# A change to a kernel

A Trainium2 kernel in raw Bass. Each change is traced through the code before it is run; then its result is given, and at the end why.

## The inputs

From the reference program:

~~~python
kernel_name = 'mk_cond_seq_d4_seqx_r4_8f9353'
~~~

The reference program's inputs, by name, type and shape:

~~~text
x: float32 [8, 512, 256]
cond_2048: float32 [8, 512]
itok_S_0_1023: int32 [512]
mask_BxSx1_fk1: float32 [8, 512, 1]
mask_BxS_ff1: float32 [8, 512]
L0_cond_ln_w: float32 [256]
L0_cond_ln_b: float32 [256]
L0_cond_Wq: float32 [256, 256]
L0_cond_bq: float32 [256]
L0_cond_Wk: float32 [256, 256]
L0_cond_bk: float32 [256]
L0_cond_Wv: float32 [256, 256]
L0_cond_bv: float32 [256]
L0_cond_W_emb: float32 [512, 512]
L0_cond_b_emb: float32 [512]
L0_cond_ln2_w: float32 [256]
L0_cond_ln2_b: float32 [256]
L0_cond_W_out: float32 [256, 256]
L0_cond_b_out: float32 [256]
L1_cond_ln_g: float32 [256]
L1_cond_ln_b: float32 [256]
L1_cond_ada_w: float32 [768, 512]
L1_cond_ada_b: float32 [768]
L1_cond_in_proj_w: float32 [1024, 256]
L1_cond_conv_w: float32 [512, 4]
L1_cond_conv_b: float32 [512]
L1_cond_x_proj_w: float32 [96, 512]
L1_cond_dt_proj_w: float32 [512, 64]
L1_cond_dt_proj_b: float32 [512]
L1_cond_A_log: float32 [512, 16]
L1_cond_D_param: float32 [512]
L1_cond_out_proj_w: float32 [256, 512]
L2_cond_norm_w: float32 [256]
L2_cond_norm_b: float32 [256]
L2_cond_q_w: float32 [256, 256]
L2_cond_q_b: float32 [256]
L2_cond_k_w: float32 [256, 256]
L2_cond_k_b: float32 [256]
L2_cond_v_w: float32 [256, 256]
L2_cond_v_b: float32 [256]
L2_cond_emb_w: float32 [512, 512]
L2_cond_emb_b: float32 [512]
L2_cond_sb_norm_w: float32 [256]
L2_cond_sb_norm_b: float32 [256]
L2_cond_out_w: float32 [256, 256]
L2_cond_out_b: float32 [256]
L3_cond_W_ada: float32 [512, 768]
L3_cond_b_ada: float32 [768]
L3_cond_gamma: float32 [256]
L3_cond_beta: float32 [256]
L3_cond_W_in: float32 [256, 1024]
L3_cond_conv_w: float32 [512, 1, 4]
L3_cond_conv_b: float32 [512]
L3_cond_W_xp: float32 [512, 96]
L3_cond_W_dt: float32 [64, 512]
L3_cond_b_dt: float32 [512]
L3_cond_A_log: float32 [512, 16]
L3_cond_D_param: float32 [512]
L3_cond_W_out: float32 [512, 256]
~~~

## The kernel

This version passes the check below. Parts that the changes do not touch are left out, as marked.

~~~python
from contextlib import ExitStack
import numpy as np
import concourse.bass as bass
from concourse import mybir
F32 = mybir.dt.float32
I32 = mybir.dt.int32
BF16 = mybir.dt.bfloat16
ALU = mybir.AluOpType
ACT = mybir.ActivationFunctionType
AX = mybir.AxisListType
P = 128
B, T, D = 8, 512, 256
TB = T // P
DH = D // P
# ... lines 15 to 20 left out
DI = 512
JB = DI // P
N = 16
R = 64
XD = R + 2 * N
# ... lines 26 to 40 left out
NVEC = _at
# ... lines 42 to 45 left out
def vec(tile, name):
    a, n = VEC_LAYOUT[name]
    return tile[:, a:a + n]
class Chain:
    def __init__(self, eng, sem, per, b):
        self.eng, self.sem, self.per, self.base, self.n = eng, sem, per, b * per, 0
# ... lines 52 to 69 left out
def linear_attention(nc, io, keep):
    with ExitStack() as ctx:
        sb = lambda name, shape: ctx.enter_context(nc.sbuf_tensor("l0_" + name, shape, F32))
        sems = Semaphores(nc, ctx)
        sem = lambda name: sems("l0_" + name)
        pb = lambda name: ctx.enter_context(nc.psum_tensor("l0_" + name, [P, 2, T], F32))
        vecs, ident, ones, eps, coef = (keep[k] for k in ("vecs", "ident", "ones", "eps", "coef"))
# ... lines 77 to 88 left out
        x_in = sb("x_in", [P, 2, TB, D])
        xn = sb("xn", [P, TB, D])
        xnT = sb("xnT", [P, DH, T])
        stats, moments, rstd = sb("stats", [P, TB, 6]), sb("moments", [P, TB, 2]), sb("rstd", [P, TB])
# ... lines 93 to 105 left out
        w_in, x_ld, heads_ok, stored = sem("w_in"), [sem("x_ld_even"), sem("x_ld_odd")], sem("heads_ok"), keep["x1_stored"]
        moments_ok, rstd_ok, xn_ok, xn_tr, xnT_ok = sem("moments"), sem("rstd"), sem("xn"), sem("xn_tr"), sem("xnT")
# ... lines 108 to 139 left out
        with nc.Block("layer0") as block:
# ... lines 141 to 204 left out
            def _(dve):
# ... lines 206 to 225 left out
                def coefs(chain, name):
                    l = STYLE.index(name)
                    two = "2" if name in ("L0", "L2") else ""
                    bias, sbias = vec(vecs, name + "_scale_b"), vec(vecs, name + "_shift_b")
# ... lines 230 to 327 left out
            def _(act):
# ... lines 329 to 340 left out
                def silu(b):
                    act.wait_ge(yn_tr, b + 1)
                    for h in range(DH):
                        last = act.activation(hT[:, h, :], ps_t[:, h, :], ACT.Silu, scale=coef[:, 0, 0, h, bass.ds(b, 1)],
                                              bias=coef[:, 0, 1, h, bass.ds(b, 1)])
                    last.then_inc(hT_ok, 1)
                    act.preload_act_table_set(EXP_LN)
                def body(b, p, has_prev, has_next):
# ... lines 349 to 351 left out
                    for h in range(DH):
                        last = act.activation(xnT[:, h, :], ps_t[:, h, :], ACT.Identity, scale=vec(vecs, "L0_ln_w")[:, h:h + 1],
                                              bias=vec(vecs, "L0_ln_b")[:, h:h + 1])
# ... lines 355 to 392 left out
            def _(pe):
# ... lines 394 to 409 left out
                def cond_turn(name):
                    for part in range(2 * DH):
                        first = part if name in ("L0", "L2") else (part + DH) % (2 * DH)
                        last = pe.transpose(turned_bank(name)[:, part * B:(part + 1) * B],
                                            cond_rows[:, STYLE.index(name), first * P:(first + 1) * P], ident[0:B, 0:B])
                    return last
                def transposed(src):
                    for h in range(DH):
                        for t in range(TB):
                            last = pe.transpose(ps_t[:, h, t * P:(t + 1) * P], src[:, t, h * P:(h + 1) * P], ident[:])
                    return last
                def project(bank, src, weight, bias):
                    for a in range(2):
                        pe.matmul(bank[:, a, :].rearrange("p (i d) -> p i d", d=D), ones_b[0:3, :], bias, start=True, stop=False, skip_group_check=True)
                        for i in range(2):
                            t = 2 * a + i
                            for k in range(DH):
                                last = pe.matmul(bank[:, a, i * D:(i + 1) * D], src[:, k, t * P:(t + 1) * P], weight[:, k, :], start=False,
                                                 stop=(k == DH - 1), skip_group_check=True)
# ... lines 429 to 435 left out
                def body(b, p, has_prev, has_next):
                    pe.wait_ge(xn_ok, b + 1)
                    transposed(xn).then_inc(xn_tr, 1)
                    if not has_prev:
                        pe.wait_ge(silu_done, 1)
                        cond_project("L0")
                        pe.wait_ge(w_in, 32)
# ... lines 443 to 460 left out
                    for t in range(TB):
                        for h in range(DH):
                            last = pe.transpose(ps_t[:].rearrange("p a (k d) -> p (a k) d", d=D)[:, t, h * P:(h + 1) * P],
                                                k_exp[:, h, t * P:(t + 1) * P], ident[:])
# ... lines 465 to 493 left out
                pe.wait_ge(cond_out, 5)
                for name in ("L1", "L2", "L3"):
                    last = cond_turn(name)
                last.then_inc(cond_tr, 1)
                turn_y(B - 1)
# ... lines 499 to 507 stand in the diff
C_LOADS = N // C_GROUP
OUT_PARTS = TB // 2
PREP_V = 1 + JB * (TAPS - 1)
def dbu_slot(s):
    return s % DBU_RING
def dbu_back(s):
    if s >= DBU_RING:
# ... lines 515 to 528 stand in the diff
    li = STYLE.index(L)
    with ExitStack() as ctx:
        sb = lambda name, shape, dt=F32: ctx.enter_context(nc.sbuf_tensor(pre + name, shape, dt))
        sems = Semaphores(nc, ctx)
        sem = lambda name: sems(pre + name)
        vecs, ident, eps, coef = (keep[k] for k in ("vecs", "ident", "eps", "coef"))
        w_in, w_x, w_dt, w_out = sb("w_in", [P, DH, 2 * DI]), sb("w_x", [P, JB, XD]), sb("w_dt", [R, DI]), sb("w_out", [P, JB, D])
        gate = sb("gate", [P, 2, D])
        a_neg = sb("a_neg", [P, JB * N])
        x_in = sb("x_in", [P, TB, D])
        stats, moments, rstd = sb("stats", [P, TB, 6]), sb("moments", [P, TB, 2]), sb("rstd", [P, TB])
# ... lines 540 to 547 stand in the diff
        duT = sb("duT", [P, 2, TB, DI])
        b_tok = sb("b_tok", [P, 2, TB, N])
# ... lines 550 to 558 stand in the diff
        x_loads = TB if gathered else 1
        res_steps = OUT_PARTS
        idx = idx_x = y_rows = None
        if gathered:
            idx = sb("idx", [P, TB], I32)
            idx_x = sb("idx_x", [P, TB], I32)
            y_rows = og[:].rearrange("p a k d -> p (a k) d")
        ps_y = ctx.enter_context(nc.psum_tensor(pre + "ps_y", [P, JB, T], F32))
        ps_dbu = ctx.enter_context(nc.psum_tensor(pre + "ps_dbu", [P, DBU_RING, T], F32))
        misc = ctx.enter_context(nc.psum_tensor(pre + "misc", [P, T], F32))
        w_ld, a_exp_ok, pad_ok, x_ld, idx_ld, idx_ok = sem("w_ld"), sem("a_exp"), sem("pad"), sem("x_ld"), sem("idx_ld"), sem("idx_ok")
        mom_ok, rstd_ok, xn_ok, xn_tr, mod_ok = sem("mom"), sem("rstd"), sem("xn"), sem("xn_tr"), sem("mod")
        in_mm, xc_ok, conv_ok, z_ok, u_ok, xd_mm, xd_ok, b_tr, b_ok = (
            sem("in_mm"), sem("xc"), sem("conv"), sem("z"), sem("u"), sem("xd_mm"), sem("xd"), sem("b_tr"), sem("b"))
# ... lines 573 to 584 stand in the diff
        def first(b):
            return isinstance(b, int) and b == 0
        def early(b):
            return isinstance(b, int) and b < 2
        def bank(b, use, i=0):
            if not first(b):
                return misc[:]
            if use in ("x", "dt", "du"):
# ... lines 593 to 600 stand in the diff
            with eng.Fori(0, 2) as two:
                body(two * 2 + 1, 1, True, True, True)
                body(two * 2 + 2, 0, True, True, True)
            body(B - 3, (B - 3) % 2, True, True, True)
            body(B - 2, (B - 2) % 2, True, True, False)
            body(B - 1, (B - 1) % 2, True, False, False)
        passed_v, passed_p = sem("passed_v"), sem("passed_p")
        with nc.Block(f"layer{layer}") as block:
            @block.sync
            def _(sp):
# ... lines 611 to 613 left out
                def load_x(b):
                    if not gathered:
                        if not first(b):
                            sp.wait_ge(xn_tr, b * DH)
                        sp.dma_start(x_in[:], rows_of(src, b)).then_inc(x_ld, 16)
                def c_out(b, p):
                    sp.wait_ge(xd_ok, b + 1)
                    sp.dma_start(io["c_rows"][p, :, :], x_dbl[R + N:XD, p, :]).then_inc(c_st, 16)
                def c_load(b, p, g):
                    if not (g < 2 and first(b)):
                        sp.wait_ge(hc_ok, b * UNITS + (g - 1) * C_GROUP * JB + CREDIT)
# ... lines 625 to 627 left out
                def gate_load(b, p):
                    if not early(b):
                        sp.wait_ge(og_ok, b * OUT_PARTS - OUT_PARTS)
                    sp.dma_start(gate[:, p, :], io["gates"][(0 if layer == 1 else 1), bass.ds(b, 1), :].to_broadcast([P, D])).then_inc(gate_ld, 16)
                def res_load(b):
                    sp.wait_ge(stored, b * 16 + 16)
                    sp.dma_start(res[:], rows_of(src, b)).then_inc(res_ld, 16)
                def out(b):
                    sp.wait_ge(res_ok, b * res_steps + res_steps + CREDIT)
                    sp.dma_start(rows_of(dst, b), res[:]).then_inc(stored, 16)
                def body(b, p, has_post, has_prep, has_far):
                    if has_post:
# ... lines 640 to 644 left out
                    if has_prep:
# ... lines 646 to 648 left out
                    if has_post:
                        if gathered:
                            for tp in range(OUT_PARTS):
                                y_store(b - 1, 1 - p, tp)
                        out(b - 1)
                    if has_prep:
                        c_load(b + 1, 1 - p, 1)
                    gate_load(b, p)
                def y_store(b, p, tp):
                    sp.wait_ge(og_ok, b * OUT_PARTS + tp + 1)
                    sp.dma_start(y_dram[p][tp * 2 * P:(tp + 1) * 2 * P, :].rearrange("(k p) d -> p k d", p=P), og[:, tp, :, :]).then_inc(y_st, 16)
                sp.sem_inc(stored, 16)
                sp.sem_inc(y_st, 16)
                load_x(0)
                for tile, name in ((w_in, "w_in"), (w_x, "w_x"), (w_dt, "w_dt"), (w_out, "w_out")):
                    sp.dma_start(tile[:], io[f"{L}_{name}"]).then_inc(w_ld, 16)
# ... lines 665 to 671 left out
                if gathered:
                    for tp in range(OUT_PARTS):
# ... lines 674 to 677 left out
            def _(act):
                act.preload_act_table_set(EXP_LN)
                act.activation(a_neg[:], vec(vecs, L + "_A_log"), ACT.Exp).then_inc(a_exp_ok, 1)
                act.wait_ge(a_ok, 1)
                def ln_rstd(b):
                    act.wait_ge(mom_ok, b + 1)
# ... lines 684 to 722 stand in the diff
                def softplus_log(b, j):
                    act.wait_ge(dt_exp, b * JB + j + 1)
                    act.activation(work[:, j, :], work[:, j, :], ACT.Ln, bias=1.0).then_inc(ln_ok, 1)
                def du_tok(b, p, t):
                    act.wait_ge(duT_tr, b * TB + t + 1)
# ... lines 728 to 742 stand in the diff
                def body(b, p, has_post, has_prep, has_far):
                    act.wait_ge(duT_ok, b * TB + TB)
                    act.wait_ge(b_ok, b + 1)
                    act.wait_ge(dbu_ok, b * UNITS - JB + CREDIT)
                    for t in range(TB):
                        last = scale_rows(p, 0, t)
                    last.then_inc(dub_ok, 1)
                    act.wait_ge(dt_ok, b * JB + JB)
                    for s in range(UNITS):
                        n, j = s // JB, s % JB
                        act.wait_ge(scan_ok, b * UNITS + s + 1 - DA_RING + CREDIT)
                        act.activation(dA[:, s % DA_RING, :], dt[:, p, j, :], ACT.Exp, scale=a_neg[:, j * N + n:j * N + n + 1]).then_inc(da_ok, 1)
                        if n + 1 < N:
                            if j == 0:
                                act.wait_ge(dbu_ok, b * UNITS + n * JB + CREDIT)
# ... lines 758 to 779 stand in the diff
                        dve.bn_stats(stats[:, t, :], x_in[:, t, :])
                def ln_stats(b):
                    for t in range(TB // 2, TB):
                        last = dve.bn_stats(stats[:, t, :], x_in[:, t, :])
                    last.then_inc(prep_v, 1)
                    dve.wait_ge(prep_v, b * PREP_V + 1)
                    dve.sem_inc(passed_v, 1)
# ... lines 787 to 795 stand in the diff
                        dve.wait_ge(xc_ok, b * JB + j + 1)
                        if j == 0 and not first(b):
                            dve.wait_ge(dt_ok, b * JB)
                        dve.tensor_scalar(work[:, j, :], conv_in[:, j, 0:T], vecs[:, wcol:wcol + 1],
                                          vec(vecs, L + "_conv_b")[:, j:j + 1], ALU.mult, ALU.add).then_inc(prep_v, 1)
                    else:
                        dve.wait_ge(prep_v, b * PREP_V + 1 + j * (TAPS - 1) + k)
                        dve.scalar_tensor_tensor(work[:, j, :], conv_in[:, j, k:k + T], vecs[:, wcol + k:wcol + k + 1], work[:, j, :],
                                                 ALU.mult, ALU.add).then_inc(prep_v if k < TAPS - 1 else conv_ok, 1)
# ... lines 805 to 824 stand in the diff
                    if tp == 0:
                        dve.wait_ge(gate_ld, b * 16 + 16)
                    dve.tensor_tensor(og[:, tp, :, :], misc[:].rearrange("p (k d) -> p k d", d=D),
                                      gate[:, p:p + 1, :].to_broadcast([P, 2, D]), ALU.mult).then_inc(og_ok, 1)
# ... lines 829 to 841 stand in the diff
                        if has_post:
# ... lines 843 to 864 stand in the diff
            def _(pool):
                pool.sem_inc(hc_ok, CREDIT)
                pool.sem_inc(res_ok, CREDIT)
                if gathered:
                    pool.wait_ge(idx_ld, 32)
                def next_rows(b):
                    pool.wait_ge(xn_tr, b * DH)
                    pool.sem_inc(passed_p, 1)
                    pool.tensor_scalar(idx_x[:], idx_x[:], float(T), None, ALU.add).then_inc(idx_ok, 1)
                def gather_x(b, t):
                    if t == 0 and not first(b):
                        pool.wait_ge(idx_ok, b)
                        pool.sem_inc(passed_p, 1)
# ... lines 878 to 884 stand in the diff
                        pool.wait_ge(res_ld, b * 16 + 16)
                    pool.tensor_tensor(res[:, 2 * tp:2 * tp + 2, :], res[:, 2 * tp:2 * tp + 2, :], og[:, tp, :, :], ALU.add).then_inc(res_ok, 1)
                def gather_y(b, p, t):
                    if t == 0:
                        pool.wait_ge(y_st, b * OUT_PARTS * 16 + OUT_PARTS * 16 + 16)
                        pool.wait_ge(res_ok, b * OUT_PARTS + CREDIT)
                        pool.sem_inc(passed_p, 1)
                    pool.indirect_dma_start(y_rows[:, t, :], None, y_dram[p], bass.IndirectOffsetOnAxis(ap=idx[:, t:t + 1], axis=0)).then_inc(yr_ld, 16)
                def residual_rows(b, tp):
# ... lines 894 to 896 left out
                    pool.tensor_tensor(res[:, 2 * tp:2 * tp + 2, :], res[:, 2 * tp:2 * tp + 2, :], y_rows[:, 2 * tp:2 * tp + 2, :], ALU.add).then_inc(res_ok, 1)
                def body(b, p, has_post, has_prep, has_far):
                    for s in range(UNITS):
# ... lines 900 to 902 left out
                        if gathered and has_post:
                            if s in (56, 57, 58, 59): gather_y(b - 1, 1 - p, s - 56)
                            if s in (62, 63): residual_rows(b - 1, s - 62)
                        if has_post:
                            if not gathered and s in (51, 54): residual(b - 1, (s - 51) // 3)
                        n, j = s // JB, s % JB
                        if s % (C_GROUP * JB) == 0:
                            g = n // C_GROUP
# ... lines 911 to 917 stand in the diff
                    next_rows(1)
                    for t in range(TB):
# ... lines 920 to 925 stand in the diff
                        gather_y(B - 1, (B - 1) % 2, t)
                    for tp in range(OUT_PARTS):
                        residual_rows(B - 1, tp)
                else:
                    for tp in range(OUT_PARTS):
                        residual(B - 1, tp)
# ... lines 932 to 938 stand in the diff
                    if first(b):
                        pass
# ... lines 941 to 970 stand in the diff
                    pe.wait_ge(xd_ok, b + 1)
                    for t in range(TB):
                        last = pe.transpose(misc[:, t * XD:(t + 1) * XD], x_dbl[:, p, t * P:(t + 1) * P], ident[0:XD, 0:XD])
                    last.then_inc(b_tr, 1)
                def dt_proj(b, p, j):
                    if first(b):
                        pass
# ... lines 978 to 984 stand in the diff
                    if first(b):
                        pass
                    elif t:
                        pe.wait_ge(duT_ok, b * TB + t)
# ... lines 989 to 995 stand in the diff
                def out_proj(b, t):
                    tp, i = t // 2, t % 2
                    if i:
# ... lines 999 to 1013 stand in the diff
                    if i:
                        last.then_inc(out_mm, 1)
                def prep_step(s, b, p, after_post):
# ... lines 1017 to 1061 stand in the diff
                            prep_step(s, b + 1, 1 - p, has_post)
                for s in range(UNITS):
# ... lines 1064 to 1070 stand in the diff
PAIRS = H2 // 2
GROUPS = 4
GH = H2 // GROUPS
GU = 2 * TB
V_COLS = P // GH
# ... lines 1076 to 1083 left out
def softmax_attention(nc, io, keep):
    with ExitStack() as ctx:
        sb = lambda name, shape, dt=F32: ctx.enter_context(nc.sbuf_tensor("l2_" + name, shape, dt))
        sems = Semaphores(nc, ctx)
        sem = lambda name: sems("l2_" + name)
        vecs, ident, ones, eps, coef = (keep[k] for k in ("vecs", "ident", "ones", "eps", "coef"))
# ... lines 1090 to 1095 left out
        x_in = sb("x_in", [P, TB, D])
        xnT = sb("xnT", [P, DH, T])
        stats, moments, rstd = sb("stats", [P, TB, 6]), sb("moments", [P, TB, 2]), sb("rstd", [P, TB])
# ... lines 1099 to 1114 left out
        ps_y = ctx.enter_context(nc.psum_tensor("l2_ps_y", [P, T], F32))
        ps_x, ps_s, ps_o = (ctx.enter_context(nc.psum_tensor("l2_" + name, [P, T], F32)) for name in ("ps_x", "ps_s", "ps_o"))
        halves = (ps_o, ps_x)
        rows_ld, split_ok, row_stack_ld, ones_ok = sem("rows_ld"), sem("split"), sem("row_stack_ld"), sem("ones")
        w_ld, fill_ok, mask_ok, mask_p1, mask_p2, mask_p3, mask_st = (
            sem("w_ld"), sem("fill"), sem("mask"), sem("mask_p1"), sem("mask_p2"), sem("mask_p3"), sem("mask_st"))
        x_ld, mom_ok, rstd_ok, xn_ok, xn_tr, xnT_ok = sem("x_ld"), sem("mom"), sem("rstd"), sem("xn"), sem("xn_tr"), sem("xnT")
        qk_mm, p1_ok, rest_ok, p2_ok, p3_ok, parts_st, stack_ld = (
            sem("qk_mm"), sem("p1"), sem("rest"), sem("p2"), sem("p3"), sem("parts_st"), sem("stack_ld"))
        v_mm, v_ok = sem("v_mm"), sem("v")
        s_mm, smax_ok, m_tr, m1_ok, mr_ok, m2p_ok, m3_ok, exp_mm, exp_ok, pv_ok, yt_ok, y_tr, y_ok, inv_ok = (
            sem("s_mm"), sem("smax"), sem("m_tr"), sem("m1"), sem("mr"), sem("m2p"), sem("m3"), sem("exp_mm"), sem("exp"), sem("pv"),
            sem("yt"), sem("y_tr"), sem("y"), sem("inv"))
        m_ld = [sem(f"m_ld{g}") for g in range(GROUPS)]
        st2_ok, mom2_ok, rstd2_ok, yn_ok, yn_tr, hT_ok, o_mm, res_ld, res_ok, stored = (
            sem("st2"), sem("mom2"), sem("rstd2"), sem("yn"), sem("yn_tr"), sem("hT"), sem("o_mm"), sem("res_ld"), sem("res"), sem("stored"))
        st_ok, ln_a, ln_b, passed = sem("st"), sem("ln_a"), sem("ln_b"), sem("passed")
# ... lines 1132 to 1138 left out
        def first(b):
            return isinstance(b, int) and b == 0
        def early(b):
            return isinstance(b, int) and b < 2
# ... lines 1143 to 1152 left out
        with nc.Block("layer2") as block:
            @block.sync
            def _(sp):
                sp.sem_inc(stored, 16)
# ... lines 1157 to 1232 left out
            def _(dve):
# ... lines 1234 to 1244 left out
                def ln_apply(b):
                    dve.wait_ge(rstd_ok, b + 1)
                    for t in range(TB):
                        last = dve.tensor_scalar(x_in[:, t, :], x_in[:, t, :], moments[:, t, 0:1], rstd[:, t:t + 1], ALU.subtract, ALU.mult)
                    last.then_inc(xn_ok, 1)
                def split(b, i, g):
                    n = b * 2 * DH + i * DH + g + 1
                    bias = vec(vecs, "L2_q_bias" if i == 0 else "L2_k_bias")[:, g:g + 1]
# ... lines 1253 to 1389 left out
            def _(act):
# ... lines 1391 to 1397 left out
                def xnT_half(b, h):
                    act.wait_ge(xn_tr, b * DH + h + 1)
                    act.activation(xnT[:, h, :], halves[h][:], ACT.Identity, scale=vec(vecs, "L2_ln_w")[:, h:h + 1],
                                   bias=vec(vecs, "L2_ln_b")[:, h:h + 1]).then_inc(xnT_ok, 1)
# ... lines 1402 to 1406 left out
                def v_part(b, p, h):
# ... lines 1408 to 1410 left out
                    for t in (2 * h, 2 * h + 1):
                        last = act.activation(v[:, p, t, :, 0:W2], halves[h][:, (t % 2) * D:(t % 2 + 1) * D].rearrange("p (h c) -> p h c", c=W2), ACT.Copy,
                                              scale=mask_t[:, bass.ds(b, 1), t])
                    last.then_inc(v_ok, 1)
                def silu_half(b, h):
                    act.wait_ge(yn_tr, b * DH + h + 1)
                    act.activation(hT[:, h, :], halves[h][:], ACT.Silu, scale=coef[:, 2, 0, h, bass.ds(b, 1)],
                                   bias=coef[:, 2, 1, h, bass.ds(b, 1)]).then_inc(hT_ok, 1)
# ... lines 1419 to 1608 left out
def build(nc, io):
    with ExitStack() as ctx:
        sb = lambda name, shape: ctx.enter_context(nc.sbuf_tensor(name, shape, F32))
        keep = {
            "vecs": sb("vecs", [P, NVEC]),
            "ident": sb("ident", [P, P]),
# ... lines 1615 to 1617 left out
            "x1_stored": [ctx.enter_context(nc.semaphore(f"x1_stored_{p}")) for p in ("even", "odd")],
# ... lines 1619 to 1628 left out
def _layout(i):
    f = {k: np.asarray(v) for k, v in i.items()}
    vecs = np.zeros((P, NVEC), np.float32)
# ... lines 1632 to 1697 left out
~~~

## The check

Each version is built for the chip and then run in the instruction-level simulator with its race detector on. The run must end, and the outputs must be finite and agree with the reference within bounds. A version can fail by a data race, a semaphore race, a deadlock, NaN or inf, wrong values, a read of memory that it has not written, or a refusal by the build. The simulator fills memory that was never written with NaN and refuses most reads of bytes that still belong to an earlier tile. The race detector takes semaphore waits and drains, with what follows from them, as order. Queue order serves between TensorE's matmuls and transposes, except in the row-tile case below; on another engine it does not order a compute instruction's write after an earlier compute instruction's read, whatever the distance. It also counts as data races, when nothing orders them, two engines on one PSUM bank and 32-partition quadrant, reads included; two matmuls from different row tiles of one tiling mode into one bank and quadrant; and two Pool instructions in which different Q7 cores both read or both write the same 16 partitions, the cores being counted from each operand's start partition. A wait on an engine's compute instruction covers its earlier compute instructions. Most reads of SBUF or PSUM bytes last written under another tensor's name are refused, padding included.

## Change 1, to the kernel above

~~~diff
--- before.py
+++ after.py
@@ -499,9 +499,8 @@
                 project_out(B - 1)
         sems.clear("layer0_clear")
 UNITS = N * JB
-DA_RING, DBU_RING = 8, 3
-PAIRED = UNITS // 2
-ADD_LAG, SUM_LAG = 3, 7
+DA_RING, DBU_RING, H_RING = 8, 3, 16
+SUM_LAG = 9
 EXP_LN = "natural_log_exp_and_others"
 CREDIT = 8
 C_GROUP = 4
@@ -515,14 +514,7 @@
         return DBU_RING
     return next(d for d in range(1, UNITS + 1) if d > s and dbu_slot(s - d + UNITS) == dbu_slot(s))
 def h_slot(s):
-    n, j = s // JB, s % JB
-    return 2 * JB + j if n % 2 else n // 2 % 2 * JB + j
-def pair_of(s):
-    return s // (2 * JB) * JB + s % JB, s - JB
-DIRECT = JB - 1
-ADDED = PAIRED - N // 2
-def adds_before(q):
-    return q // JB * (JB - 1) + min(q % JB, DIRECT)
+    return s % H_RING
 def mamba(nc, io, keep, layer, src, dst, gathered):
     pre = f"l{layer}_"
     L = f"L{layer}"
@@ -540,8 +532,8 @@
         modT = sb("modT", [P, DH, T])
         conv_in = sb("conv_in", [P, JB, T + TAPS - 1])
         work = sb("work", [P, JB, T])
-        u = sb("u", [P, 2, JB, T])
-        z = sb("z", [P, 2, JB, T])
+        u = sb("u", [P, JB, T])
+        z = sb("z", [P, 2, TB, DI])
         x_dbl = sb("x_dbl", [XD, 2, T])
         dt_in = conv_in[:, :, TAPS - 1:]
         dt = sb("dt", [P, 2, JB, T])
@@ -550,9 +542,7 @@
         c_all = sb("c_all", [P, 2, C_GROUP, T])
         dub = sb("dub", [P, 2, TB, DI])
         dA = sb("dA", [P, DA_RING, T])
-        diag_d = sb("diag_d", [P, JB, P])
-        shift = sb("shift", [P, TB])
-        h = sb("h", [P, 3 * JB, T])
+        h = sb("h", [P, H_RING, T])
         y = sb("y", [P, JB, T])
         og = sb("og", [P, 2, 2, D])
         res = sb("res", [P, TB, D])
@@ -573,12 +563,13 @@
         dt_mm, dti_ok, ln_ok, dt_ok, du_ok, duT_tr, duT_ok = (
             sem("dt_mm"), sem("dti"), sem("ln"), sem("dt"), sem("du"), sem("duT_tr"), sem("duT"))
         c_st, c_ld = sem("c_st"), [sem("c_ld0"), sem("c_ld1")]
-        dub_ok, da_ok, dbu_ok, scan_ok, hc_ok, add_ok, sum_ok = (
-            sem("dub"), sem("da"), sem("dbu"), sem("scan"), sem("hc"), sem("add"), sem("sum"))
+        dub_ok, da_ok, dbu_ok, scan_ok, hc_ok, sum_ok = (
+            sem("dub"), sem("da"), sem("dbu"), sem("scan"), sem("hc"), sem("sum"))
+        z_mm, zs_ok, skip_ok, y_tr, yd_ok = sem("z_mm"), sem("zs"), sem("skip"), sem("y_tr"), sem("yd")
         y_ok, out_mm, og_ok, res_ld, res_ok, stored, y_st, yr_ld = (
             sem("y"), sem("out_mm"), sem("og"), sem("res_ld"), sem("res"), sem("stored"), sem("y_st"), sem("yr_ld"))
-        gate_ld, prep_v, ln_step, dt_exp, a_ok, shift_ok, diag_ok = (
-            sem("gate_ld"), sem("prep_v"), sem("ln_step"), sem("dt_exp"), sem("a_ok"), sem("shift"), sem("diag_d"))
+        gate_ld, prep_v, ln_step, dt_exp, a_ok, dtr_ok = (
+            sem("gate_ld"), sem("prep_v"), sem("ln_step"), sem("dt_exp"), sem("a_ok"), sem("dtr"))
         def rows_of(ap, b):
             return ap[bass.ds(b * T, T), :].rearrange("(k p) d -> p k d", p=P)
         y_dram = (io["y_even"], io["y_odd"])
@@ -593,8 +584,6 @@
                 return ps_y[:, i, :]
             if use == "xn":
                 return ps_dbu[:, i, :]
-            if use == "z":
-                return (ps_dbu[:, 2, :], misc[:], ps_dbu[:, 0, :], ps_dbu[:, 1, :])[i]
             return ps_dbu[:, 2, :] if use == "xd" else misc[:]
         def batches(eng, body):
             body(0, 0, False, True, True)
@@ -684,39 +673,38 @@
                     act.activation(rstd[:], moments[:, :, 1], ACT.Ln, bias=eps[:]).then_inc(ln_step, 1)
                     act.wait_ge(ln_step, b + 1)
                     act.activation(rstd[:], rstd[:], ACT.Exp, scale=-0.5).then_inc(rstd_ok, 1)
-                def ln_apply(b):
-                    act.wait_ge(shift_ok, b + 1)
-                    for t in range(TB):
-                        last = act.activation(x_in[:, t, :], x_in[:, t, :], ACT.Identity, scale=rstd[:, t:t + 1], bias=shift[:, t:t + 1])
-                    last.then_inc(xn_ok, 1)
                 def mod(b, half):
                     act.wait_ge(xn_tr, b * DH + half + 1)
                     act.activation(modT[:, half, :], bank(b, "xn", half), ACT.Identity, scale=coef[:, li, 0, half, bass.ds(b, 1)],
                                    bias=coef[:, li, 1, half, bass.ds(b, 1)]).then_inc(mod_ok, 1)
                 def x_part(b, j):
-                    act.wait_ge(in_mm, b * 2 * JB + 2 * j + 1)
+                    act.wait_ge(in_mm, b * JB + j + 1)
                     act.activation(conv_in[:, j, TAPS - 1:], bank(b, "x", j), ACT.Copy).then_inc(xc_ok, 1)
-                def z_part(b, p, j):
-                    act.wait_ge(in_mm, b * 2 * JB + 2 * j + 2)
-                    if j == 0:
+                def z_part(b, p, t):
+                    act.wait_ge(z_mm, b * TB + t + 1)
+                    if t == 0:
                         if not early(b):
                             act.wait_ge(y_ok, b * JB - JB)
-                    act.activation(z[:, p, j, :], bank(b, "z", j), ACT.Copy).then_inc(z_ok, 1)
-                def silus(b, p):
+                    act.activation(z[:, p, t, :], misc[:], ACT.Copy).then_inc(z_ok, 1)
+                def silu_u(b):
                     act.wait_ge(conv_ok, b * JB + JB)
-                    act.activation(u[:, p, :, :], work[:], ACT.Silu).then_inc(u_ok, 1)
-                    act.wait_ge(z_ok, b * JB + JB)
-                    act.activation(z[:, p, :, :], z[:, p, :, :], ACT.Silu).then_inc(u_ok, 1)
-                    act.preload_act_table_set(EXP_LN)
+                    if not first(b):
+                        act.wait_ge(sum_ok, b * UNITS - UNITS + JB + H_RING)
+                    act.activation(u[:], work[:], ACT.Silu).then_inc(u_ok, 1)
+                def silu_z(b, p):
+                    act.wait_ge(z_ok, b * TB + TB)
+                    act.activation(z[:, p, :, :], z[:, p, :, :], ACT.Silu).then_inc(zs_ok, 1)
+                def turned(b, j):
+                    act.wait_ge(y_tr, b * JB + j + 1)
+                    act.activation(y[:, j, :], misc[:], ACT.Copy).then_inc(yd_ok, 1)
                 def xd(b, p):
                     act.wait_ge(xd_mm, b + 1)
                     if not early(b):
                         act.wait_ge(c_st, b * 16 - 16)
                     act.activation(x_dbl[:, p, :], bank(b, "xd")[0:XD, :], ACT.Copy).then_inc(xd_ok, 1)
-                def dt_raw(b, j):
-                    act.wait_ge(dt_mm, b * JB + j + 1)
-                    act.activation(dt_in[:, j, :], bank(b, "dt", j), ACT.Identity, bias=vec(vecs, L + "_dt_b")[:, j:j + 1])
-                    act.activation(work[:, j, :], bank(b, "dt", j), ACT.Abs, bias=vec(vecs, L + "_dt_b")[:, j:j + 1]).then_inc(dti_ok, 1)
+                def softplus_abs(b, j):
+                    act.wait_ge(dtr_ok, b * JB + j + 1)
+                    act.activation(work[:, j, :], dt_in[:, j, :], ACT.Abs).then_inc(dti_ok, 1)
                 def softplus_exp(b, j):
                     act.wait_ge(dti_ok, b * JB + j + 1)
                     act.activation(work[:, j, :], work[:, j, :], ACT.Exp, scale=-1.0).then_inc(dt_exp, 1)
@@ -728,15 +716,12 @@
                     act.activation(duT[:, p, t, :], bank(b, "du", t), ACT.Copy).then_inc(duT_ok, 1)
                 def prep_step(s, b, p):
                     if s == 3: ln_rstd(b)
-                    if s == 6: ln_apply(b)
                     if s in (10, 12): mod(b, (s - 10) // 2)
                     if s in (14, 18, 22, 26): x_part(b, (s - 14) // 4)
-                    if s in (16, 20, 24, 28): z_part(b, p, (s - 16) // 4)
-                    if s == 32: silus(b, p)
                     if s == 36: xd(b, p)
-                    if s in (40, 42, 44, 46): dt_raw(b, (s - 40) // 2)
-                    if s in (41, 43, 45, 47): softplus_exp(b, (s - 41) // 2)
-                    if s in (42, 44, 46, 48): softplus_log(b, (s - 42) // 2)
+                    if s in (43, 45, 47, 49): softplus_abs(b, (s - 43) // 2)
+                    if s in (44, 46, 48, 50): softplus_exp(b, (s - 44) // 2)
+                    if s in (45, 47, 49, 51): softplus_log(b, (s - 45) // 2)
                     if s in (57, 59, 61, 63): du_tok(b, p, (s - 57) // 2)
                 def scale_rows(p, n, t):
                     return act.activation(dub[:, n % 2, t, :], duT[:, p, t, :], ACT.Copy, scale=b_tok[:, p, t, n:n + 1])
@@ -758,22 +743,30 @@
                             last = scale_rows(p, n + 1, j)
                             if j == TB - 1:
                                 last.then_inc(dub_ok, 1)
+                        if s in (1, 3, 5, 7): z_part(b, p, s // 2)
+                        if has_post and s in (16, 20, 24, 28): turned(b - 1, (s - 16) // 4)
+                        if s == 32:
+                            if has_prep:
+                                silu_u(b + 1)
+                            silu_z(b, p)
+                            act.preload_act_table_set(EXP_LN)
                         if has_prep:
                             prep_step(s, b + 1, 1 - p)
                 for s in range(UNITS):
+                    if s == 32:
+                        silu_u(0)
+                        act.preload_act_table_set(EXP_LN)
                     prep_step(s, 0, 0)
                 batches(act, body)
+                for j in range(JB):
+                    turned(B - 1, j)
             @block.vector
             def _(dve):
                 dve.memset(conv_in[:, :, 0:TAPS - 1], 0.0).then_inc(pad_ok, 1)
                 dve.sem_inc(scan_ok, CREDIT)
-                dve.sem_inc(add_ok, CREDIT)
                 dve.wait_ge(pad_ok, 1)
                 dve.wait_ge(a_exp_ok, 1)
                 dve.tensor_scalar(a_neg[:], a_neg[:], -1.0, None, ALU.mult).then_inc(a_ok, 1)
-                for j in range(JB):
-                    last = dve.tensor_scalar(diag_d[:, j, :], ident[:], vec(vecs, L + "_D")[:, j:j + 1], None, ALU.mult)
-                last.then_inc(diag_ok, 1)
                 def ln_stats_half(b):
                     dve.wait_ge(x_ld, (b + 1) * 16 * x_loads)
                     for t in range(TB // 2):
@@ -787,9 +780,13 @@
                     for t in range(TB):
                         last = dve.bn_aggr(moments[:, t, :], stats[:, t, :])
                     last.then_inc(mom_ok, 1)
-                def ln_shift(b):
-                    dve.wait_ge(rstd_ok, b + 1)
-                    dve.scalar_tensor_tensor(shift[:], moments[:, :, 0], -1.0, rstd[:], ALU.mult, ALU.mult).then_inc(shift_ok, 1)
+                def ln_apply(b, part):
+                    if part == 0:
+                        dve.wait_ge(rstd_ok, b + 1)
+                    for t in (2 * part, 2 * part + 1):
+                        last = dve.tensor_scalar(x_in[:, t, :], x_in[:, t, :], moments[:, t, 0:1], rstd[:, t:t + 1], ALU.subtract, ALU.mult)
+                    if part:
+                        last.then_inc(xn_ok, 1)
                 def tap(b, j, k):
                     wcol = VEC_LAYOUT[L + "_conv_w"][0] + j * TAPS
                     if k == 0:
@@ -805,20 +802,19 @@
                 def b_copy(b, p):
                     dve.wait_ge(b_tr, b + 1)
                     dve.tensor_copy(b_tok[:, p, :, :], misc[:, 0:TB * XD].rearrange("p (t c) -> p t c", c=XD)[:, :, R:R + N]).then_inc(b_ok, 1)
+                def dt_raw(b, j):
+                    dve.wait_ge(dt_mm, b * JB + j + 1)
+                    dve.tensor_scalar(dt_in[:, j, :], bank(b, "dt", j), vec(vecs, L + "_dt_b")[:, j:j + 1], None, ALU.add).then_inc(dtr_ok, 1)
                 def softplus_sum(b, p, j):
                     dve.wait_ge(ln_ok, b * JB + j + 1)
                     dve.scalar_tensor_tensor(dt[:, p, j, :], dt_in[:, j, :], 0.0, work[:, j, :], ALU.max, ALU.add).then_inc(dt_ok, 1)
                 def y_gate(b, p, j):
-                    dve.wait_ge(sum_ok, b * PAIRED + PAIRED - JB + j + 1 + CREDIT)
+                    dve.wait_ge(sum_ok, b * UNITS + UNITS - JB + j + 1 + H_RING)
                     if j == 0:
                         dve.wait_ge(out_mm, b * OUT_PARTS + 1)
-                        dve.wait_ge(u_ok, b * 2 + 2)
-                    dve.tensor_tensor(y[:, j, :], ps_y[:, j, :], z[:, p, j, :], ALU.mult).then_inc(y_ok, 1)
-                def add_states(b, s):
-                    if s // JB % 2 and s % JB != DIRECT:
-                        q, s0 = pair_of(s)
-                        dve.wait_ge(hc_ok, b * UNITS + s + 1 + CREDIT)
-                        dve.tensor_tensor(h[:, h_slot(s0), :], h[:, h_slot(s0), :], h[:, h_slot(s), :], ALU.add).then_inc(add_ok, 1)
+                        dve.wait_ge(zs_ok, b + 1)
+                    dve.tensor_tensor(y[:, j, :].rearrange("p (t c) -> p t c", c=P), ps_y[:, j, :].rearrange("p (t c) -> p t c", c=P),
+                                      z[:, p, :, j * P:(j + 1) * P], ALU.mult).then_inc(y_ok, 1)
                 def out_gate(b, p, tp):
                     dve.wait_ge(out_mm, b * OUT_PARTS + tp + 2)
                     dve.wait_ge(res_ok, b * res_steps + CREDIT)
@@ -829,13 +825,12 @@
                 def prep_step(s, b, p):
                     if s == 0: ln_stats_half(b)
                     if s == 1: ln_stats(b)
-                    if s == 4: ln_shift(b)
+                    if s in (4, 5): ln_apply(b, s - 4)
                     if 15 <= s < 15 + JB * TAPS: tap(b, (s - 15) // TAPS, (s - 15) % TAPS)
                     if s == 37: b_copy(b, p)
-                    if s in (44, 46, 48, 50): softplus_sum(b, p, (s - 44) // 2)
+                    if s in (40, 42, 44, 46): dt_raw(b, (s - 40) // 2)
+                    if s in (46, 48, 50, 52): softplus_sum(b, p, (s - 46) // 2)
                 def post_step(s, b, p):
-                    if s < ADD_LAG: add_states(b, UNITS - ADD_LAG + s)
-                    if s in (4, 5, 6, 7): y_gate(b, p, s - 4)
                     if s in (49, 52): out_gate(b, p, (s - 49) // 3)
                 def body(b, p, has_post, has_prep, has_far):
                     for s in range(UNITS):
@@ -843,22 +838,18 @@
                             post_step(s, b - 1, 1 - p)
                         dve.wait_ge(da_ok, b * UNITS + s + 1)
                         dve.wait_ge(dbu_ok, b * UNITS + s + 1 + CREDIT)
-                        if s // JB % 2 and s % JB == DIRECT:
-                            dve.wait_ge(sum_ok, b * PAIRED + pair_of(s)[0] - JB + 1 + CREDIT)
-                        elif s // JB % 2:
-                            dve.wait_ge(add_ok, b * ADDED + adds_before(pair_of(s)[0]) - (JB - 1) + 1 + CREDIT)
-                        else:
-                            dve.wait_ge(sum_ok, b * PAIRED + pair_of(s + JB)[0] - 2 * JB + 1 + CREDIT)
+                        dve.wait_ge(sum_ok, b * UNITS + s + 1)
                         dve.tensor_tensor_scan(h[:, h_slot(s), :], dA[:, s % DA_RING, :], ps_dbu[:, dbu_slot(s), :],
                                                0.0, ALU.mult, ALU.add).then_inc(scan_ok, 1)
-                        if s >= ADD_LAG:
-                            add_states(b, s - ADD_LAG)
+                        if has_post and s in (5, 6, 7, 8): y_gate(b - 1, 1 - p, s - 5)
                         if has_prep:
                             prep_step(s, b + 1, 1 - p)
                 for s in range(UNITS):
                     prep_step(s, 0, 0)
                 dve.wait_ge(w_ld, 16 * 4)
                 batches(dve, body)
+                for j in range(JB):
+                    y_gate(B - 1, (B - 1) % 2, j)
                 for s in range(UNITS):
                     post_step(s, B - 1, (B - 1) % 2)
             @block.gpsimd
@@ -878,7 +869,12 @@
                     pool.indirect_dma_start(x_in[:, t, :], None, src[:, :], bass.IndirectOffsetOnAxis(ap=idx_x[:, t:t + 1], axis=0)).then_inc(x_ld, 16)
                 def dt_u(b, p, j):
                     pool.wait_ge(dt_ok, b * JB + j + 1)
-                    pool.tensor_tensor(dt_in[:, j, :], dt[:, p, j, :], u[:, p, j, :], ALU.mult).then_inc(du_ok, 1)
+                    pool.tensor_tensor(dt_in[:, j, :], dt[:, p, j, :], u[:, j, :], ALU.mult).then_inc(du_ok, 1)
+                def skip_term(b, j):
+                    pool.wait_ge(xd_mm, b + 1)
+                    pool.wait_ge(du_ok, b * JB + j + 1)
+                    pool.sem_inc(passed_p, 1)
+                    pool.tensor_scalar(u[:, j, :], u[:, j, :], vec(vecs, L + "_D")[:, j:j + 1], None, ALU.mult).then_inc(skip_ok, 1)
                 def residual(b, tp):
                     pool.wait_ge(og_ok, b * OUT_PARTS + tp + 1)
                     if tp == 0:
@@ -911,7 +907,8 @@
                             pool.wait_ge(c_ld[g % 2], b * 32 + (g // 2) * 16 + 16)
                         pool.wait_ge(scan_ok, b * UNITS + s + 1 + CREDIT)
                         pool.tensor_tensor(h[:, h_slot(s), :], h[:, h_slot(s), :], c_all[:, (n // C_GROUP) % 2, n % C_GROUP, :], ALU.mult).then_inc(hc_ok, 1)
-                        if has_prep and s in (44, 46, 48, 50): dt_u(b + 1, 1 - p, (s - 44) // 2)
+                        if has_prep and s in (46, 48, 50, 52): dt_u(b + 1, 1 - p, (s - 46) // 2)
+                        if has_prep and s in (54, 56, 58, 60): skip_term(b + 1, (s - 54) // 2)
                 if gathered:
                     for t in range(TB):
                         gather_x(0, t)
@@ -920,6 +917,8 @@
                         gather_x(1, t)
                 for j in range(JB):
                     dt_u(0, 0, j)
+                for j in range(JB):
+                    skip_term(0, j)
                 batches(pool, body)
                 if gathered:
                     for t in range(TB):
@@ -932,7 +931,7 @@
             @block.tensor
             def _(pe):
                 pe.sem_inc(dbu_ok, CREDIT)
-                pe.sem_inc(sum_ok, CREDIT)
+                pe.sem_inc(sum_ok, H_RING)
                 pe.sem_inc(out_mm, 1)
                 def xn_half(b, half):
                     pe.wait_ge(xn_ok, b + 1)
@@ -941,30 +940,52 @@
                     elif half:
                         pe.wait_ge(mod_ok, b * DH + 1)
                     else:
-                        pe.wait_ge(duT_ok, b * TB)
+                        pe.wait_ge(z_ok, b * TB)
                     for t in range(TB):
                         last = pe.transpose(bank(b, "xn", half)[:, t * P:(t + 1) * P], x_in[:, t, half * P:(half + 1) * P], ident[:])
                     last.then_inc(xn_tr, 1)
-                def in_proj(b, e):
+                def in_proj(b, e, after_post):
                     if e == 0:
                         pe.wait_ge(mod_ok, b * DH + DH)
                     elif first(b):
                         pass
-                    elif e < JB:
-                        pe.wait_ge(z_ok, b * JB + e)
+                    elif after_post:
+                        pe.wait_ge(yd_ok, (b - 2) * JB + e)
                     else:
-                        pe.wait_ge(xc_ok, b * JB + e - JB + 1)
+                        pe.wait_ge(xc_ok, b * JB + e)
                     for k in range(DH):
-                        last = pe.matmul(bank(b, "x", e) if e < JB else bank(b, "z", e - JB), w_in[:, k, e * P:(e + 1) * P], modT[:, k, :], start=(k == 0), stop=(k == DH - 1))
+                        last = pe.matmul(bank(b, "x", e), w_in[:, k, e * P:(e + 1) * P], modT[:, k, :], start=(k == 0), stop=(k == DH - 1))
                     last.then_inc(in_mm, 1)
-                def z_proj(b, e):
-                    in_proj(b, JB + e)
-                def x_proj(b, p, half):
+                def z_proj(b, t):
+                    if t == 0:
+                        pe.wait_ge(duT_ok, b * TB + TB)
+                    else:
+                        pe.wait_ge(z_ok, b * TB + t)
+                    for k in range(DH):
+                        last = pe.matmul(misc[:], modT[:, k, t * P:(t + 1) * P], w_in[:, k, DI:2 * DI], start=(k == 0), stop=(k == DH - 1))
+                    last.then_inc(z_mm, 1)
+                def y_turn(b, j, x_too):
+                    pe.wait_ge(y_ok, b * JB + j + 1)
+                    if x_too:
+                        pe.wait_ge(xc_ok, (b + 2) * JB + j + 1)
+                    elif j:
+                        pe.wait_ge(yd_ok, b * JB + j)
+                    elif isinstance(b, int) and b == B - 1:
+                        pe.wait_ge(og_ok, b * OUT_PARTS)
+                    else:
+                        pe.wait_ge(z_ok, b * TB + 2 * TB)
+                    for t in range(TB):
+                        last = pe.transpose(misc[:, t * P:(t + 1) * P], y[:, j, t * P:(t + 1) * P], ident[:])
+                    last.then_inc(y_tr, 1)
+                def x_proj(b, half, after_post):
                     if half == 0:
-                        pe.wait_ge(u_ok, b * 2 + 1)
-                        pe.wait_ge(z_ok, b * JB + JB)
+                        pe.wait_ge(u_ok, b + 1)
+                        if after_post:
+                            pe.wait_ge(yd_ok, b * JB - JB)
+                        else:
+                            pe.wait_ge(xc_ok, b * JB + JB)
                     for k in (2 * half, 2 * half + 1):
-                        last = pe.matmul(bank(b, "xd")[0:XD, :], w_x[:, k, :], u[:, p, k, :], start=(k == 0), stop=(k == JB - 1), skip_group_check=True)
+                        last = pe.matmul(bank(b, "xd")[0:XD, :], w_x[:, k, :], u[:, k, :], start=(k == 0), stop=(k == JB - 1), skip_group_check=True)
                     if half:
                         last.then_inc(xd_mm, 1)
                 def b_turn(b, p):
@@ -978,7 +999,7 @@
                     elif j == 0:
                         pe.wait_ge(b_ok, b + 1)
                     else:
-                        pe.wait_ge(dti_ok, b * JB + j)
+                        pe.wait_ge(dtr_ok, b * JB + j)
                     pe.matmul(bank(b, "dt", j), w_dt[:, j * P:(j + 1) * P], x_dbl[0:R, p, :], start=True, stop=True).then_inc(dt_mm, 1)
                 def du_turn(b, t, after_post):
                     pe.wait_ge(du_ok, b * JB + JB)
@@ -989,7 +1010,7 @@
                     elif after_post:
                         pe.wait_ge(og_ok, b * OUT_PARTS - OUT_PARTS)
                     else:
-                        pe.wait_ge(dti_ok, b * JB + JB)
+                        pe.wait_ge(dtr_ok, b * JB + JB)
                     for j in range(JB):
                         last = pe.transpose(bank(b, "du", t)[:, j * P:(j + 1) * P], dt_in[:, j, t * P:(t + 1) * P], ident[:])
                     last.then_inc(duT_tr, 1)
@@ -999,15 +1020,11 @@
                         pass
                     elif tp:
                         pe.wait_ge(og_ok, b * OUT_PARTS + tp)
-                    elif isinstance(b, int) and b == B - 1:
-                        pe.wait_ge(y_ok, b * JB + JB)
-                        pe.wait_ge(og_ok, b * OUT_PARTS)
-                    elif isinstance(b, int) and b == B - 2:
-                        pe.wait_ge(y_ok, b * JB + JB)
-                        pe.wait_ge(duT_ok, b * TB + 2 * TB)
+                    elif isinstance(b, int) and b >= B - 2:
+                        pe.wait_ge(yd_ok, b * JB + JB)
                     else:
-                        pe.wait_ge(y_ok, b * JB + JB)
-                        pe.wait_ge(dti_ok, b * JB + 3 * JB)
+                        pe.wait_ge(yd_ok, b * JB + JB)
+                        pe.wait_ge(dtr_ok, b * JB + 3 * JB)
                     for k in range(JB):
                         last = pe.matmul(misc[:, i * D:(i + 1) * D], y[:, k, t * P:(t + 1) * P], w_out[:, k, :], start=(k == 0), stop=(k == JB - 1),
                                          skip_group_check=True)
@@ -1017,45 +1034,41 @@
                     if first(b) and s == 10:
                         pe.wait_ge(w_ld, 16 * 4)
                     if s in (9, 11): xn_half(b, (s - 9) // 2)
-                    if s in (12, 16, 20, 24): in_proj(b, (s - 12) // 4)
-                    if s in (14, 18, 22, 26): z_proj(b, (s - 14) // 4)
-                    if s in (34, 35): x_proj(b, p, s - 34)
+                    if s in (12, 16, 20, 24): in_proj(b, (s - 12) // 4, after_post)
+                    if s in (34, 35): x_proj(b, s - 34, after_post)
                     if s == 37: b_turn(b, p)
                     if s in (39, 41, 43, 45): dt_proj(b, p, (s - 39) // 2)
                     if s in (56, 58, 60, 62): du_turn(b, (s - 56) // 2, after_post)
-                def skip_term(b, p, j):
-                    if first(b):
-                        if j == 0:
-                            pe.wait_ge(diag_ok, 1)
-                    else:
-                        pe.wait_ge(y_ok, b * JB - JB + j + 1)
-                    pe.matmul(ps_y[:, j, :], diag_d[:, j, :], u[:, p, j, :], start=True, stop=False, skip_group_check=True)
-                def sum_states(b, p, s):
+                def add_turned(j, src, start, stop):
+                    for t in range(TB):
+                        last = pe.matmul(ps_y[:, j, t * P:(t + 1) * P], src[:, t * P:(t + 1) * P], ident[:], is_transpose=True,
+                                         start=(start and t == 0), stop=stop, skip_group_check=True)
+                    return last
+                def sum_states(b, s):
                     n, j = s // JB, s % JB
-                    if n % 2:
-                        q, s0 = pair_of(s)
-                        if q < JB:
-                            skip_term(b, p, j)
-                        if j == DIRECT:
-                            pe.wait_ge(hc_ok, b * UNITS + s + 1 + CREDIT)
-                            pe.matmul(ps_y[:, j, :], ident[:], h[:, h_slot(s0), :], start=False, stop=False, skip_group_check=True)
-                            pe.matmul(ps_y[:, j, :], ident[:], h[:, h_slot(s), :], start=False, stop=(n == N - 1), skip_group_check=True).then_inc(sum_ok, 1)
-                        else:
-                            pe.wait_ge(add_ok, b * ADDED + adds_before(q) + 1 + CREDIT)
-                            pe.matmul(ps_y[:, j, :], ident[:], h[:, h_slot(s0), :], start=False, stop=(n == N - 1), skip_group_check=True).then_inc(sum_ok, 1)
+                    if n == 0:
+                        if not first(b):
+                            pe.wait_ge(y_ok, b * JB - JB + j + 1)
+                        pe.wait_ge(skip_ok, b * JB + j + 1)
+                        add_turned(j, u[:, j, :], True, False)
+                    pe.wait_ge(hc_ok, b * UNITS + s + 1 + CREDIT)
+                    add_turned(j, h[:, h_slot(s), :], False, n == N - 1).then_inc(sum_ok, 1)
                 def body(b, p, has_post, has_prep, has_far):
                     for s in range(UNITS):
                         n, j = s // JB, s % JB
                         if s >= SUM_LAG:
-                            sum_states(b, p, s - SUM_LAG)
+                            sum_states(b, s - SUM_LAG)
                         elif has_post:
-                            sum_states(b - 1, 1 - p, UNITS - SUM_LAG + s)
+                            sum_states(b - 1, UNITS - SUM_LAG + s)
                         if j == 0:
                             pe.wait_ge(dub_ok, b * N + n + 1)
                         pe.wait_ge(scan_ok, b * UNITS + s + 1 - dbu_back(s) + CREDIT)
                         for t in range(TB):
                             last = pe.transpose(ps_dbu[:, dbu_slot(s), t * P:(t + 1) * P], dub[:, n % 2, t, j * P:(j + 1) * P], ident[:])
                         last.then_inc(dbu_ok, 1)
+                        if s in (0, 2, 4, 6): z_proj(b, s // 2)
+                        if has_post and s in (14, 18, 22, 26):
+                            y_turn(b - 1, (s - 14) // 4, has_prep)
                         if has_post and s in (47, 48, 50, 51):
                             out_proj(b - 1, (47, 48, 50, 51).index(s))
                         if has_prep:
@@ -1064,7 +1077,9 @@
                     prep_step(s, 0, 0, False)
                 batches(pe, body)
                 for s in range(UNITS - SUM_LAG, UNITS):
-                    sum_states(B - 1, (B - 1) % 2, s)
+                    sum_states(B - 1, s)
+                for j in range(JB):
+                    y_turn(B - 1, j, False)
                 for t in range(TB):
                     out_proj(B - 1, t)
         sems.clear(f"layer{layer}_clear")
~~~

### Trace

1. Hunks in order.
- Constants: H_RING = 16, SUM_LAG = 9; pairing helpers go; h_slot(s) = s % 16.
- Buffers: u single, z token-major [P, 2, TB, DI], h 16 slots; diag_d and shift go.
- Semaphores: add, shift and diag_d go; z_mm, zs, skip, y_tr, yd and dtr come. The "z" bank choice goes.
- ACT: ln_apply leaves; silus splits; turned and softplus_abs arrive.
- DVE: ln_apply and dt_raw arrive; y_gate is strided and moves to s = 5..8; add_states goes.
- Pool: skip_term scales u by D.
- PE: z_proj per token tile, y_turn, add_turned; misc waits rewritten; sum_ok credit becomes 16.

2. Space per partition: u −8 KiB, h +8 KiB, diag_d −2 KiB, shift −16 B, z unchanged. The footprint shrinks. Semaphores grow by three against the 256 on the core, of which some are reserved; the full list is left out, but nothing printed suggests exhaustion.

3. Does the h ring hold? The scan waits `sum_ok, b * UNITS + s + 1` with a credit of 16, so unit s−16 must be summed. b=0, s=0: 1 ≤ 16, passes. s=16: 17 needs one sum, unit 0, slot 0. b=1, s=15: 80 needs 64 sums, so unit 63, slot 15. 64 % 16 = 0 keeps slots aligned across batches. PE sums unit 63 of the old batch at its s=8, which needs only scan 5 of the new one. No cycle, and the Pool multiply is covered through hc_ok before the sum.

4. Does add_turned accumulate correctly? Skip pass: t=0 has start=True and clears the bank's bits; t=1..3 find clear bits and overwrite their own 128 columns. The h passes have start=False and add. The Trainium skill's PSUM page limits "never accumulates" to transposes of 1- or 2-byte elements, and says an fp32 transpose sets its bits; these are fp32. Input and output dtypes match. How the builder treats an accumulating transpose is the residual risk. Another j is another bank, so interleaved groups do not clear each other.

5. Layout: ps_y[:, j, t·128..] holds tokens on partitions and channels of block j. z_proj computes modT[:, k, t].T @ w_in[:, k, 512:1024], 128×512, one bank. y_gate multiplies (t c) by z[:, p, t, j·128..], the same token and channel. y_turn and turned restore channels on partitions before out_proj. Shapes and values agree.

6. Who guards ps_y? Batch 0 uses banks 0..3 for x, dt and du. dt_proj(0) follows xc_ok ≥ 4 in x_proj. du_turn(0) waits du_ok ≥ 4, which follows dt_ok and thus all DVE dt_raw reads. The ACT du reads end before `pe.wait_ge(duT_ok, b * TB + TB)` in z_proj, ahead of the first sum at s=9. Later, unit (n=0, j) waits y_ok ≥ 4b−4+j+1, which is y_gate(b−1, j).

7. misc in a middle body b=3, preparing 4 and finishing 2.
- z_proj(3,0): duT_ok ≥ 16, last du read. z_proj(3,t): z_ok ≥ 12+t.
- xn_half(4,0): z_ok ≥ 16, z_part(3,3). Half 1: mod_ok ≥ 9.
- in_proj(4,0): mod_ok ≥ 10. y_turn(2,0): xc_ok ≥ 17, x_part(4,0). in_proj(4,1): yd_ok ≥ 9, turned(2,0). y_turn(2,3): xc_ok ≥ 20.
- x_proj(4): yd_ok ≥ 12, turned(2,3). b_turn waits xd_ok; dt_proj waits b_ok, then dtr_ok ≥ 16+j.
- out_proj(2,0): dtr_ok ≥ 20, dt_raw(4,3). du_turn(4,0): og_ok ≥ 6, out_gate(2,1).
Every reader is waited for.

8. misc at the ends. Body 0: in_proj(1,e) waits xc_ok ≥ 4+e, x_proj(1) xc_ok ≥ 8, du_turn(1,0) dtr_ok ≥ 8. Body 7: y_turn(6,0) waits z_ok ≥ 6·4+8 = 32, z_part(7,3); out_proj(6) waits yd_ok ≥ 28. Tail: y_turn(7,0) waits og_ok ≥ 14, out_gate(6,1); out_proj(7) waits yd_ok ≥ 32. In body 6, out_proj(5) takes the else branch: dtr_ok ≥ 32, which preparing batch 7 supplies.

9. Is single-buffered u safe? silu_u(b+1) at ACT s=32 waits sum_ok ≥ 64b+4+16, so sums 0..3 of batch b are complete, each after its skip transposes. x_proj(b) and the Pool uses precede those through skip_ok. skip_term waits xd_mm (PE has read the unscaled u) and du_ok (dt_u has read it), then scales. PE reads it only after skip_ok ≥ 4b+j+1. This closes read and write orders both ways.

10. modT: z_proj(b) reads it at s ≤ 6; mod(b+1) writes after xn_tr from PE instructions issued later, and PE completes in order. z: z_part(b,0) waits y_ok ≥ 4(b−1), hence y_gate(b−2), the last reader of that parity. y: y_gate waits out_mm ≥ 2b+1 including the credit, so out_proj of the previous batch has finished reading.

11. Same-engine hazards. ln_apply overwrites x_in that bn_stats read: bn_stats → prep_v → mom_ok → ACT → rstd_ok → DVE. The next bn_aggr overwrites moments after a prep_v wait whose increment follows ln_apply. dt_raw overwrites conv_in that tap read: conv_ok → silu_u → u_ok → x_proj → dt_mm. softplus_abs overwrites work that silu_u read: the same chain plus dtr_ok. softplus_sum reads dt_raw's output behind ln_ok. turned overwrites y after y_tr.

12. Deadlock? ACT may lead the scan by 8. z_part(b,3) at ACT s=7 wants PE s=6, which needs scan 3 and dub for n=1, filled by ACT s=3. turned(0) at 16 wants PE 14, which wants x_part at ACT 14 and y_gate at DVE 5. silu_u at ACT 32 wants the tap at DVE 30, with dA and dub ready. DVE 37 wants PE 37, PE 34 wants ACT 32. DVE 46 wants ACT 45, which wants DVE 42. PE 47 wants DVE 46, which wants PE 45. PE 56 wants Pool 52, which wants DVE 52 and ACT 51. All point backwards. Tail: PE sums, DVE gates, PE turns, ACT copies alternate without a cycle.

13. Counters: in_mm now rises 4 per batch and x_part waits 4b+j+1. u_ok rises once per batch, x_proj waits b+1. zs_ok rises once, and y_gate waits b+1. dti_ok keeps 4 per batch. Each is incremented only by compute instructions of one engine, so no ambiguous wait appears. The Pool skip starts on partition 0 in all operands and stays out of PSUM; y_gate has one PSUM input.

14. Weighing: no fault found. The riskiest access is silu_u overwriting single-buffered u, closed by `act.wait_ge(sum_ok, b * UNITS - UNITS + JB + H_RING)`. The riskiest semantic is the accumulating fp32 transpose, which the bit rules support. The forecast is that the run should end with matching outputs.

Verdict before the run: it passes the check (chance of passing: 87 in 100).

### Result

The version passed the check. It also gave the right result on a Trainium2 chip.

## Why change 1 passed

A near version failed with a data race:

~~~text
PsumBankConflict: PSUM bank conflict (core 0): Activation READ(l1_ps_y) and the earlier DVE READ(l1_ps_y) both use PSUM bank 0, partitions 0-31, and nothing orders them: the earlier instruction is DVE instruction #361 and engine Activation is only synchronized with DVE instructions through #359.
[cut]
~~~

From that version to this one (the hunks that bear on the fault; 7 others are left out):

~~~diff
--- before.py
+++ after.py
@@ -703,7 +703,7 @@
                         act.wait_ge(c_st, b * 16 - 16)
                     act.activation(x_dbl[:, p, :], bank(b, "xd")[0:XD, :], ACT.Copy).then_inc(xd_ok, 1)
-                def dt_raw(b, j):
-                    act.wait_ge(dt_mm, b * JB + j + 1)
-                    act.activation(work[:, j, :], bank(b, "dt", j), ACT.Abs, bias=vec(vecs, L + "_dt_b")[:, j:j + 1]).then_inc(dti_ok, 1)
+                def softplus_abs(b, j):
+                    act.wait_ge(dtr_ok, b * JB + j + 1)
+                    act.activation(work[:, j, :], dt_in[:, j, :], ACT.Abs).then_inc(dti_ok, 1)
                 def softplus_exp(b, j):
                     act.wait_ge(dti_ok, b * JB + j + 1)
~~~

The dangerous place is the dt projection. DVE's `dt_raw` waits for the matmul through `dt_mm` and reads `bank(b, "dt", j)`. ACT also needs that value for softplus. Here ACT takes it from SBUF: `act.activation(work[:, j, :], dt_in[:, j, :], ACT.Abs)`, behind `act.wait_ge(dtr_ok, b * JB + j + 1)`. Only DVE reads the matmul's result from the bank, and `dt_in` is written before ACT reads it.

The near version had ACT read the same bank after only `act.wait_ge(dt_mm, b * JB + j + 1)`, while DVE's read waited on the same matmul. Nothing ordered the two reads. The message names l1_ps_y, PSUM bank 0, an Activation READ and a DVE READ. For batch 0 `bank` returns `ps_y[:, i, :]`, so the pair is likely the two reads at b=0, j=0. Later batches would meet on `misc` (not run).

The deciding rule, in the message and in the Trainium skill's PSUM page, is that two engines on one bank and quadrant conflict even when both only read. A wait on both `dti_ok` and `dtr_ok` before bank reuse would protect the next write, not one read from the other. With one reader, `dtr_ok` alone suffices.

ps_y's accumulation also holds: only the skip pass's t=0 has start=True.

The trace in hindsight. Steps 6, 7 and 8 carry the verdict: the waits recount correctly, for example dtr_ok ≥ 20 for out_proj(2,0) and z_ok ≥ 32 for y_turn(6,0). They ask whether each bank's reader finishes before PE writes again. None asks whether two engines read one result at once, so the risk shown by the near version was closed only implicitly, by step 6 naming DVE as dt's reader and step 11 placing `dtr_ok` before softplus_abs. Step 14 named `u` as riskiest instead. Step 12's "tap at DVE 30" rests on the left-out value of TAPS, and step 2 on a left-out semaphore list. The result settles the open doubt in steps 4 and 14: accumulating fp32 transposes work in the simulator and gave the right result on the chip.

To carry over. When a change splits the reading of one PSUM result between ACT and DVE, check that the two reads are ordered with each other as well as with the matmul, or that one engine reads the bank and hands the other an SBUF copy behind a semaphore.
